# A change to a kernel

A Trainium2 kernel in raw Bass. Each change is traced through the code before it is run; then its result is given, and at the end why.

## The inputs

From the reference program:

~~~python
kernel_name = 'mk_prb_d1_jaxref_r4_2a484f'
_drawn_inputs = setup_inputs
def setup_inputs(seed: int=0):
    np.random.seed(seed)
    _w = jnp.asarray
    def _L0_attn_setup():
        import jax, jax.numpy as jnp
        import numpy as np
        N_HEADS = 16
        D_MODEL = 256
        SEQ_LEN = 512
        BATCH = 4
        key = jax.random.key(seed)
        k1, k2, k3 = jax.random.split(key, 3)
        std = 1.0 / np.sqrt(D_MODEL)
        x = jax.random.normal(k1, (BATCH, SEQ_LEN, D_MODEL), dtype=jnp.float32)
        w_qkv = std * jax.random.normal(k2, (D_MODEL, 3 * D_MODEL), dtype=jnp.float32)
        w_o = std * jax.random.normal(k3, (D_MODEL, D_MODEL), dtype=jnp.float32)
        return {'x': x, 'w_qkv': w_qkv, 'w_o': w_o}
    _L0_attn_in = _L0_attn_setup()
    def _L0_ffn_setup():
        import jax, jax.numpy as jnp
        import numpy as np
        B, T, C, E, K, CAP, H = (8, 512, 256, 8, 2, 1024, 1024)
        key = jax.random.key(seed)
        ks = jax.random.split(key, 6)
        s = 0.02
        return {'x': jax.random.normal(ks[0], (B, T, C), jnp.float32), 'rw1': s * jax.random.normal(ks[1], (C, H), jnp.float32), 'rb1': jnp.zeros((H,), jnp.float32), 'rw2': s * jax.random.normal(ks[2], (H, E), jnp.float32), 'rb2': jnp.zeros((E,), jnp.float32), 'ew1': s * jax.random.normal(ks[3], (E, C, H), jnp.float32), 'eb1': jnp.zeros((E, H), jnp.float32), 'ew2': s * jax.random.normal(ks[4], (E, H, C), jnp.float32), 'eb2': jnp.zeros((E, C), jnp.float32)}
    _L0_ffn_in = _L0_ffn_setup()
    _d = {'L0_attn_x': _L0_attn_in['x'], 'L0_attn_w_qkv': _L0_attn_in['w_qkv'], 'L0_attn_w_o': _L0_attn_in['w_o'], 'L0_ffn_rw1': _L0_ffn_in['rw1'], 'L0_ffn_rb1': _L0_ffn_in['rb1'], 'L0_ffn_rw2': _L0_ffn_in['rw2'], 'L0_ffn_rb2': _L0_ffn_in['rb2'], 'L0_ffn_ew1': _L0_ffn_in['ew1'], 'L0_ffn_eb1': _L0_ffn_in['eb1'], 'L0_ffn_ew2': _L0_ffn_in['ew2'], 'L0_ffn_eb2': _L0_ffn_in['eb2']}
    _x0 = _d['L0_attn_x']
    _d['L0_attn_x'] = jax.random.normal(jax.random.fold_in(jax.random.key(seed), 1), (8, 1024, 256), dtype=_x0.dtype)
    del _x0
    return _d
def setup_inputs(seed=0):
    import zlib
    import numpy as np
    out = dict(_drawn_inputs(seed))
    spreads = {'L0_ffn_rb1': (0.0, 0.1),
     'L0_ffn_rb2': (0.0, 0.1),
     'L0_ffn_eb1': (0.0, 0.423),
     'L0_ffn_eb2': (0.0, 0.1)}
    factors = {}
    for name, (base, spread) in spreads.items():
        noise = np.random.default_rng([zlib.crc32(name.encode()), seed]).standard_normal(out[name].shape)
        drawn = base * np.exp(spread * noise) if base else spread * noise
        out[name] = jnp.asarray(drawn.astype(out[name].dtype))
    for name, factor in factors.items():
        out[name] = (out[name] * factor).astype(out[name].dtype)
    return out
~~~

## The kernel

This version passes the check below. Parts that the changes do not touch are left out, as marked.

~~~python
import struct
from contextlib import ExitStack
import concourse.bass as bass
from concourse import mybir
F32 = mybir.dt.float32
F32R = mybir.dt.float32r
BF16 = mybir.dt.bfloat16
U32 = mybir.dt.uint32
I32 = mybir.dt.int32
ALU = mybir.AluOpType
ACT = mybir.ActivationFunctionType
AX = mybir.AxisListType.X
P = 128
BIG = 1.0e30
# ... lines 15 to 21 left out
def layer_kernel(nc, x, w_qkv, w_o, rw1, rb1, rw2, rb2, ew1, eb1, ew2, eb2, out):
    B, T, C = x.shape
    N = B * T
    H = rw1.shape[1]
# ... lines 26 to 30 left out
    BLK = 512
    TB = BLK // P
    HG = 4
    NG = NH // HG
    U = B * NG
    KT = T // P
    NT = len(TERMS_Q)
    KR = NT * DH
    ROW = 272
    TOKC, PVC = C, C + 4
    CH = 256
    PB = 4
    NB = N // BLK
    assert (C, H, E, T, B) == (256, 1024, 8, 1024, 8) and N // BLK == 2 * B
# ... lines 45 to 47 left out
    vhd = nc.dram_tensor("v_ones", (B, NG, P, KT, HG * 32), F32).ap()
    outf = out.rearrange("b t d -> (b t) d")
    ctx = ExitStack()
    with ctx:
        def sb(name, shape, dt=F32, stack=ctx):
            return stack.enter_context(nc.sbuf_tensor(name, shape, dt))
        def sem(name):
            return ctx.enter_context(nc.semaphore(name))
        ident = sb("ident", [P, P])
        causal = sb("causal", [P, 512], BF16)
        before = sb("before", [P, P], BF16)
# ... lines 59 to 64 left out
        qs = [sb(f"qs{i}", [P, 2, HG, 512], BF16) for i in range(2)]
        ks = [sb(f"ks{i}", [P, 2, HG, 512], BF16) for i in range(4)]
        wstage = sb("wstage", [P, 2048])
        mxA = [sb(f"mxA{i}", [P, HG, 4]) for i in range(2)]
        mxB = [sb(f"mxB{i}", [P, HG, 4, 2]) for i in range(2)]
        mxBr = sb("mxBr", [P, HG * 4])
        mparts = [sb(f"mparts{i}", [16, MROWS, P], BF16) for i in range(2)]
        banks = [ctx.enter_context(nc.psum_tensor(f"bank{i}", [P, 512], F32)) for i in range(8)]
# ... lines 73 to 90 left out
        fill = sb("fill", [P, 8, ROW], F32, p1)
        xn = [sb(f"xn{i}", [P, TB, ROW], F32, p1) for i in range(2)]
        xn += [fill[:, TB * i:TB * (i + 1), :] for i in range(2)]
# ... lines 94 to 107 left out
        slots = [sb(f"slot{i}", [P, 2 * TB], U32, p1) for i in range(PB)]
        p1.close()
        p2 = ctx
        vh = [sb(f"vh{i}", [P, KT, HG, 32], F32, p2) for i in range(2)]
        qs += [sb("qs2", [P, 2, HG, 512], BF16, p2)]
        w1h = sb("w1h", [P, 2048], F32R, p2)
        w1l = sb("w1l", [P, 2048], F32R, p2)
        pt = [sb(f"pt{i}", [P, HG, 512], F32, p2) for i in range(2)]
        qs += [sb("qs3", [P, 2, HG, 512], BF16, p2)]
        att = [sb(f"att{i}", [P, 512], F32, p2) for i in range(2)]
        attc = sb("attc", [P, KC, T], F32, p2)
        atth = sb("atth", [P, KC, T], F32R, p2)
        attl = sb("attl", [P, KC, T], F32R, p2)
        den = sb("den", [P, 512], F32, p2)
# ... lines 122 to 168 left out
        lt_done = sem("logit_parts_read")
# ... lines 170 to 172 left out
        p_read = sem("places_read")
# ... lines 174 to 186 left out
        mp_ready = sem("max_parts_ready")
        m_rows = [sem("max_rows_early"), sem("max_rows_late")]
        s2_ready = sem("s2_ready")
        exp_done = sem("exp_done")
        masked = sem("exps_masked")
        av_done = sem("av_done")
        den_ready = sem("den_ready")
# ... lines 194 to 198 left out
        f_act = sem("f_act")
        f_dve = sem("f_dve")
        dhi_done = sem("dispatched_hi_done")
        tok_done = sem("token_rows_copied")
        h_hi = sem("h_hi_done")
        h_split = sem("h_split")
        w1_ld, w2_ld = sem("w1_loaded"), sem("w2_loaded")
        w1_hi, w2_hi = sem("w1_hi"), sem("w2_hi")
        w1_split, w2_split = sem("w1_split"), sem("w2_split")
        eb_ready = sem("expert_bias_ready")
        eb2_ld = sem("eb2_loaded")
        xd_ready = [sem(f"xd_ready{i}") for i in range(2)]
        eo_ready = sem("expert_rows_ready")
        added = sem("rows_added")
        ringG = banks[0:4]
        bT = banks[4:6]
        bL, bR = banks[6], banks[7]
        ACT_M, DVE_M = (0, 1, 2, 3, 4, 5, 6, 7), ()
        GA, GD = len(ACT_M) + 2, len(DVE_M) + 4
        def g_end(g):
            if g < 8:
                return ("A", ACT_M.index(g)) if g in ACT_M else ("D", DVE_M.index(g))
            return ("A", len(ACT_M) + g - 8) if g < 10 else ("D", len(DVE_M) + g - 10)
        def g_value(n, g):
            if g < 0:
                n, g = n - 1, g + 14
            who, k = g_end(g)
            return (g_act, (n + 2) * GA + k + 1) if who == "A" else (g_dve, (n + 2) * GD + k + 1)
# ... lines 227 to 252 stand in the diff
        ADD = {uk: n for n, uk in enumerate(ADDS)}
        def add_done(n):
            return 16 + 16 * (n + 1)
        STEP2 = [(0, k) for k in range(4)] + [(1, k) for k in range(8)]
        STEP1 = [(q, 0) for q in range(4)] + [(4, 0), (4, 1), (5, 0), (6, 0), (7, 1), (7, 0), (6, 1), (5, 1)]
        NS = 12
        DIAG = [s for s, (c, kt) in enumerate(STEP2) if P * kt >= 512 * c]
        APART = 1000
        WORK = {"P": 4, "T": 4, "M": 1, "H": 12, "S": 24, "W": 12}
        def widths(slot):
            s, j = slot // HG, slot % HG
            qt, kc = STEP1[s]
# ... lines 265 to 271 stand in the diff
            parts = parts_of(u)
            total = sum(WORK[k[0]] for k in parts)
            own, others = [], []
            for slot in range(NS * HG):
                n2, n1, av = widths(slot)
                if u == U - 1:
                    n1 = 0
                own.append((n2 + n1 + 4 * av) / 256)
                vec = 0.5 + 2.9 * n1 / 256 + (4.5 if ATT0 <= slot < ATT0 + 4 or (u and ATT1 <= slot < ATT1 + 4) else 0)
# ... lines 281 to 287 stand in the diff
                        for slot, (o, w) in enumerate(zip(others, own))]
                if sum(fill) >= total:
                    break
                level += 0.02
            extra = sum(fill) - total
            for slot in reversed(range(NS * HG)):
                cut = min(extra, fill[slot], 1)
# ... lines 295 to 309 stand in the diff
                    room -= n
                    if done == WORK[parts[k][0]]:
                        ends[parts[k]] = slot
                        k, done = k + 1, 0
                slots.append(got)
            assert k == len(parts)
            return slots, ends
        SCHEDULE = [schedule(u) for u in range(U)]
        def slices(u, slot):
            return SCHEDULE[u][0][slot]
        def after(u, slot, kinds, lag):
            return [k for k, z in SCHEDULE[u][1].items() if k[0] in kinds and slot == z + lag]
        def unended(u, kinds, lag):
            return [k for k, z in SCHEDULE[u][1].items() if k[0] in kinds and NS * HG <= z + lag]
        def att_value(b, gg, c):
            return 4 * b + {(0, 0): 1, (0, 1): 2, (1, 0): 3, (1, 1): 4}[gg, c]
        EARLY = list(range(6, 14))
        def early_chunks(n, pair):
            return [6 * EARLY.index(n) + 2 * pair + i for i in range(2)] if n in EARLY else []
        def wq_given(k, s):
            w = wqs[:, k, :]
            if s < 2:
                return w.rearrange("p (g j s d) -> p s g d j", s=3, d=DH, j=HG)[:, s, :, :, :]
            return w.rearrange("p (h s d) -> p h s d", s=3, d=DH)[:, :, 2, :]
        def wq_part(w, k, s):
            w = w[:, k, C * s:C * (s + 1)]
            return w.rearrange("p (g d j) -> p g d j", d=DH, j=HG) if s < 2 else w.rearrange("p (h d) -> p h d", d=DH)
        block = ctx.enter_context(nc.Block())
        @block.sync
        def _(sp):
# ... lines 340 to 356 left out
            for a in range(E):
                sp.dma_start(disp[a * CAP:(a + 1) * CAP, :].rearrange("(n p) r -> p n r", p=P),
                             fill[:, :, :]).then_inc(s_fill, 16)
            def load_stack(dst, which, terms, b, g, ready):
                for t, part in enumerate(terms):
                    sp.dma_start(dst[DH * t:DH * (t + 1), :, :, :].rearrange("r c j t -> r c (j t)"),
                                 qkd[b, which, part, :, HG * DH * g:HG * DH * (g + 1), :]
                                 .rearrange("c (d j) t -> d c (j t)", d=DH)).then_inc(ready, 16)
            def load_v(b, g, buf):
                sp.dma_start(vh[buf][:, :, :, :], vhd[b, g, :, :, :]).then_inc(v_ready[buf], 16)
# ... lines 367 to 375 left out
            def store_max(u, h, g):
                sp.wait_ge(mp_ready, 1 + 2 * u + h + 1)
# ... lines 378 to 381 left out
            def loads(i, p):
                n = 2 * i + p
                sp.wait_ge(ln_done, n + 2)
                if n + 2 < NB:
# ... lines 386 to 388 left out
            def stores(i, p):
# ... lines 390 to 392 left out
                for g in range(NG):
                    sp.dma_start(vhd[i, g, :, TB * p:TB * (p + 1), :],
                                 vst[:, :, HG * g:HG * (g + 1), :].rearrange("p t j e -> p t (j e)")
# ... lines 396 to 400 left out
            for n in range(NB):
# ... lines 402 to 414 left out
                if n == NB - 2:
                    store_max(0, 0, 0)
            for k in range(4):
                sp.wait_ge(q_stored[k], 16 + 16 * NB)
            sp.wait_ge(v_stored, 16 + 16 * 4 * NB)
# ... lines 420 to 422 left out
            def pack(u, c):
# ... lines 424 to 428 left out
                for j in range(HG):
                    row = DH * (HG * (g % 2) + j)
                    sp.dma_start(attc[row:row + DH, g // 2, 512 * c:512 * (c + 1)], att[c][32 * j:32 * j + DH, :]
                                 ).then_inc(att_moved[c], 16)
            for u in range(U):
                b, g = u // NG, u % NG
                store_max(u, 1, g)
                if u + 1 < U:
                    sp.wait_ge(av_done, 2 + NS * u)
# ... lines 438 to 440 left out
                if u + 2 < U:
# ... lines 442 to 444 left out
                if u == 0:
                    for i in range(PB):
                        sp.wait_ge(scat[i], 16 + 128 * (NB // PB))
                    load_disp(0, 0)
                if 0 < u < U - 1:
                    s, v = f_end(chunk_use(u))
                    sp.wait_ge(s, v)
                if u + 1 < U:
                    load_disp(u + 1, (u + 1) % 2)
                if g == 0:
                    if u:
                        s, v = f_end(USE[(u - 1, "S1")])
# ... lines 457 to 466 left out
                if u + 1 < U:
# ... lines 468 to 471 left out
            pack(U - 1, 1)
# ... lines 473 to 475 left out
            for i in range(2):
                sp.wait_ge(v_ready[i], 16 * U // 2)
                sp.wait_ge(xd_ready[i], 16 * U // 2)
            sp.wait_ge(w2_ld, 16 * B)
            sp.wait_ge(m_rows[0], 16 * MROWS * (U + 1))
            for c in range(2):
                sp.wait_ge(att_moved[c], 64 * (U + 1))
        @block.gpsimd
        def _(pool):
            pool.sem_inc(split_done, 4)
            nc.gpsimd.memset(ident[:, :], 0.0)
# ... lines 487 to 498 left out
            nc.gpsimd.affine_select(out=ident[:, :], in_=ident[:, :], compare_op=ALU.not_equal, fill=1.0, base=0,
                                    pattern=[[-1, P]], channel_multiplier=1)
            nc.gpsimd.affine_select(out=causal[:, 512 - P:512], in_=causal[:, 512 - P:512], compare_op=ALU.is_ge,
                                    fill=-BIG, base=0, pattern=[[-1, P]], channel_multiplier=1)
            nc.gpsimd.affine_select(out=before[:, :], in_=before[:, :], compare_op=ALU.is_gt, fill=0.0, base=0,
                                    pattern=[[1, P]], channel_multiplier=-1)
            for j in range(4):
                nc.gpsimd.affine_select(out=sum4[:, :], in_=sum4[:, :], compare_op=ALU.not_equal, fill=1.0,
# ... lines 507 to 514 left out
            for a, (lo, hi) in zip((*scat, added), ((0, 16), (16, 32), (32, 48), (48, 64), (64, 128))):
                pool.dma_start(spare[lo:hi, 0:P], ident[lo:hi, :]).then_inc(a, 16)
            fi = fill[:, :, :].bitcast(I32)
            nc.gpsimd.memset(fill[:, :, :], 0.0).then_inc(c_fill, 1)
# ... lines 519 to 540 left out
            def scatter(n, k):
                p = n % PB
                for t in range(TB):
                    nc.gpsimd.indirect_dma_start(
                        out=disp, out_offset=bass.IndirectOffsetOnAxis(
                            ap=slots[p][:, TB * k + t:TB * k + t + 1], axis=0),
# ... lines 547 to 549 left out
            def low_w(e, i, hi_sem, done, wh, wl):
                pool.wait_ge(hi_sem, 4 * e + i + 1)
                q = slice(512 * i, 512 * (i + 1))
                nc.gpsimd.tensor_tensor(wl[:, q], wstage[:, q], wh[:, q].bitcast(F32), ALU.subtract).then_inc(done, 1)
            def mask(u, s):
                pool.wait_ge(exp_done, 2 + 48 * u + 4 * s + 4)
                settled()
                nc.gpsimd.affine_select(out=pt[s % 2][:, :, 0:P], in_=pt[s % 2][:, :, 0:P], compare_op=ALU.is_ge,
                                        fill=0.0, base=0, pattern=[[0, HG], [1, P]], channel_multiplier=-1
# ... lines 559 to 569 left out
            def part(u, k):
# ... lines 571 to 584 left out
                if k[0] == "W":
                    r = int(k[1])
                    s, v = f_end(USE[(u, k)])
                    pool.wait_ge(s, v)
                    settled()
                    add_wo((u - 1) // NG if u == U else u // NG - 1, r, add_done(ADD[(u, k)] - 1))
            for n in range(NB):
                if n + 2 < NB:
# ... lines 593 to 595 left out
                if n == NB - 1:
# ... lines 597 to 604 left out
            for u in range(U):
                b, g = u // NG, u % NG
                for slot in range(NS * HG):
                    if slot % HG == HG - 1 and slot // HG in DIAG:
                        mask(u, slot // HG)
# ... lines 610 to 618 left out
                    w = slot - SCHEDULE[u][1]["H3"] - 4
# ... lines 620 to 629 left out
            for r in range(4):
                if r == 2:
                    low_att(B - 1, 1, 1)
                part(U, f"W{r}")
            pool.wait_ge(added, add_done(len(ADDS) - 1))
        @block.scalar
        def _(act):
# ... lines 637 to 641 left out
            def high(k, n, q):
                act.wait_ge(xT_ready, n + 1)
                nc.scalar.activation(xTh[q][:, k, :], bT[k][:, :], ACT.Copy).then_inc(hi_done, 1)
# ... lines 645 to 657 left out
            for i in range(NB // PB):
                for p in range(PB):
# ... lines 660 to 664 left out
                    if n + 1 < NB:
# ... lines 666 to 673 left out
                    def first(k):
                        act.wait_ge(q_stored[k], 16 * (n + 1))
                        act.wait_ge(g_ready, 14 * n + 10 + k + 1)
                        nc.scalar.activation(qst[k][:, 0, :], ringG[(14 * p + 10 + k) % 4][:, :], ACT.Copy
                                             ).then_inc(b1_done, 1)
                    def second(k):
                        s, v = g_value(n, 10 + k)
                        act.wait_ge(s, v)
                        nc.scalar.activation(qst[k][:, 1, :], res[k][:, :], ACT.Copy).then_inc(b2_done, 1)
                    first(0)
                    first(1)
                    second(0)
                    second(1)
                    first(2)
                    first(3)
                    act.wait_ge(gap_ready, n + 1)
                    nc.scalar.activation(one["egap"][:, :], one["gap"][:, :], ACT.Exp).then_inc(e_done, 1)
                    if n == NB - 1:
                        act.wait_ge(g_ready, 14 * n + 8)
                        for w in range(4):
                            high_w(0, w, w1_ld, w1_hi, w1h)
                    second(2)
                    second(3)
            act.sem_inc(exp_done, 2)
            RS = 1.0 / float(C) ** 0.5
            def exps(u, s, j):
                c, kt = STEP2[s]
                nq = 512 * (c + 1) - max(P * kt, 512 * c)
# ... lines 702 to 708 stand in the diff
                                     ).then_inc(dhi_done, 1)
            def part(u, k):
                b = u // NG
                if k in ("P", "T"):
                    act.wait_ge(f_ready, f_full(u, k))
                    high_chunk(f_bank(u, k))
                if k[0] == "H":
                    r = int(k[1])
                    act.wait_ge(eb_ready, b + 1)
                    act.wait_ge(h_split, 4 * u + r + 1)
                    act.wait_ge(f_ready, f_full(u, k))
                    for m in range(2):
                        o = nc.scalar.activation(hf[r % 2][:, m, :], f_bank(u, k)[:, CH * m:CH * (m + 1)], ACT.Relu,
                                                 bias=ebias[:, 2 * r + m:2 * r + m + 1])
                    o.then_inc(f_act, 1)
                if k[0] == "W":
                    r = int(k[1])
                    n = [i for i, (v, kk) in enumerate(ADDS) if kk in (f"W{r}", f"W{(r + 2) % 4}") and i < ADD[(u, k)]]
                    act.wait_ge(added, add_done(n[-1]) if n else add_done(-1))
                    act.wait_ge(f_ready, f_full(u, k))
                    nc.scalar.activation(wob[r % 2][:, :, :], f_bank(u, k)[:, :].rearrange("p (t c) -> p t c", t=2),
                                         ACT.Copy).then_inc(f_act, 1)
            def high_att(b, gg, c, moved):
                act.wait_ge(att_moved[c], moved)
                q = slice(512 * c, 512 * (c + 1))
                nc.scalar.activation(atth[:, gg, q], attc[:, gg, q], ACT.Copy).then_inc(att_hi, 1)
            def high_h(u, k):
                r = int(k[1])
                s, v = f_end(USE[(u, k)])
                act.wait_ge(s, v)
                nc.scalar.activation(hh[:, 2 * r:2 * r + 2, :], hf[r % 2][:, :, :], ACT.Copy).then_inc(h_hi, 1)
            for u in range(U):
                b, g = u // NG, u % NG
                for slot in range(NS * HG):
                    exps(u, slot // HG, slot % HG)
# ... lines 744 to 747 left out
                    w = slot - SCHEDULE[u][1]["H3"] - 3
                    if g == NG - 1 and b + 1 < B and 0 <= w < 4:
                        if w == 0:
                            act.wait_ge(f_ready, f_full(u, "H3"))
                        high_w(b + 1, w, w1_ld, w1_hi, w1h)
                    w2_at = 32 if u == 0 else 4
                    if g == 0 and 0 <= slot - w2_at < 4:
                        if u == 0 and slot == w2_at:
                            act.wait_ge(v_stored, 16 + 64 * NB)
                            for k in range(4):
                                act.wait_ge(q_stored[k], 16 + 16 * NB)
# ... lines 759 to 769 left out
            for r in range(4):
                if r == 2:
                    high_att(B - 1, 1, 1, 64 + 64 * U)
                part(U, f"W{r}")
        @block.vector
        def _(dve):
# ... lines 776 to 782 left out
            dve.sem_inc(lt_done, 1)
            dve.sem_inc(p_read, 1)
            dve.sem_inc(s1_max, APART + 2)
            dve.sem_inc(att_done, 2)
            dve.sem_inc(mp_ready, 1)
            dve.sem_inc(den_ready, 3)
# ... lines 789 to 813 left out
            def low(k, n, q):
                dve.wait_ge(hi_done, 2 * n + k + 1)
                nc.vector.tensor_tensor(xTl[q][:, k, :], bT[k][:, :], xTh[q][:, k, :].bitcast(F32), ALU.subtract
# ... lines 817 to 845 left out
            def choice(n):
# ... lines 847 to 850 left out
                for k, (lg, top, f, oh) in enumerate((("lg", "top0", "f0", "oh0"), ("lg2", "top1", "f1", "oh1"))):
# ... lines 852 to 855 left out
                    link(nc.vector.tensor_reduce(one[top][:, :], S_[lg][:, :, :], AX, ALU.max))
                    link(nc.vector.tensor_tensor(S_["eq"][:, :, :], S_[lg][:, :, :], bc(one[top][:, :]), ALU.is_equal))
# ... lines 858 to 876 left out
            def positions(n):
                q = n % PB
                dve.wait_ge(p_ready, n + 1)
                pos = bR[:, 64:64 + TB * E].rearrange("p (t e) -> p t e", e=E)
                link(nc.vector.tensor_reduce(msum[:, :], m8[:, :, :].rearrange("p t e -> p e t"), AX, ALU.add))
                nc.vector.tensor_tensor(carry[:, :], carry[:, :], msum[:, :], ALU.add)
                nc.vector.tensor_scalar(S_["over"][:, :, :], pos, float(CAP), float(1 << 20), ALU.is_ge, ALU.mult)
                link(nc.vector.tensor_tensor(S_["place"][:, :, :], pos, S_["slotbase"][:, :, :], ALU.add))
                nc.vector.tensor_tensor(S_["cand"][:, :, :], S_["place"][:, :, :], S_["over"][:, :, :], ALU.add
                                        ).then_inc(p_read, 1)
                dve.wait_ge(p_read, n + 2)
                for k in range(2):
                    o = nc.vector.tensor_tensor(S_[f"sel{k}"][:, :, :], S_[f"oh{k}"][:, :, :], S_["cand"][:, :, :], ALU.mult)
                    if k == 1:
                        link(o)
                for k in range(2):
                    o = nc.vector.tensor_reduce(slotf[q][:, k, :], S_[f"sel{k}"][:, :, :], AX, ALU.add)
                link(o)
                nc.vector.tensor_copy(slots[q][:, :], slotf[q][:, :, :].rearrange("p k t -> p (k t)")
                                      ).then_inc(slot_ready, 1)
            def reduce(u, s, j, par, pair):
                qt, kc = STEP1[s]
                nk = 512 if kc < qt // 4 else P * (qt % 4 + 1)
                dve.wait_ge(s1_ready, 48 * u + 4 * s + j + 1)
                dst = mxA[par][:, j, qt:qt + 1] if qt < 4 else mxB[par][:, j, qt - 4, kc:kc + 1]
                bank = pair[j % 2][:, 0:nk]
                if kc == qt // 4:
                    dve.sem_inc(dve_passed, 1)
                    nc.vector.tensor_tensor_reduce(bank, bank, causal[:, 512 - nk:512], 1.0, LOWEST, ALU.add, ALU.max,
# ... lines 906 to 916 stand in the diff
                                               ).then_inc(mp_ready, 1)
            def late_max(u, par):
                dve.wait_ge(s1_max, APART + 2 + 48 * (u + 1))
                nc.vector.tensor_reduce(mxBr[:, :], mxB[par][:, :, :, :].rearrange("p j t k -> p (j t) k"), AX, ALU.max
                                        ).then_inc(mb_ready, 1)
            def early(n, pair):
                for i in early_chunks(n, pair):
                    reduce(0, i // HG, i % HG, 0, bT)
            for n in range(NB):
                if n:
                    rest(n - 1, 2)
                    rest(n - 1, 3)
                    weights(n - 1)
                if n + 1 < NB:
                    q, times = (n + 1) % PB, (n + 1) // PB
                    normalize(n + 1, (n + 1) % 2, q, 16 + 128 * times)
                if n:
                    positions(n - 1)
                early(n, 0)
                if n + 1 < NB:
                    for c in range(KC):
                        low(c, n + 1, (n + 1) % 2)
                if n + 2 < NB:
                    statistics(n + 2, n % 2, n // 2 + 2)
                early(n, 1)
                dve.wait_ge(l_ready, n + 1)
                nc.vector.tensor_copy(ltp[:, :], bL[:, :]).then_inc(lt_done, 1)
# ... lines 944 to 950 stand in the diff
            rest(NB - 1, 3)
            weights(NB - 1)
            positions(NB - 1)
            def attend(u, g, c, stage):
                D = 3 * (2 * u + c) + 3
                cells = den[:, :].rearrange("p (n r) -> p n r", r=32)
# ... lines 957 to 963 stand in the diff
                if stage == 2:
                    dve.wait_ge(den_ready, D + 2)
                    nc.vector.tensor_tensor(cells[:, :, 0:DH], cells[:, :, 0:DH],
                                            rsum[:, :].rearrange("p (n a) -> p n a", a=1).to_broadcast([P, 16, DH]),
                                            ALU.mult).then_inc(den_ready, 1)
                if stage == 3:
                    dve.wait_ge(den_ready, D + 3)
                    dve.wait_ge(att_moved[c], 64 + 64 * u)
                    nc.vector.transpose(att[c][:, :], den[:, :]).then_inc(att_done, 1)
            def chunk_rows(c):
                i, e = c % 2, c // NG
                dve.wait_ge(xd_ready[i], 16 * (c // 2 + 1))
                nc.vector.tensor_copy(tok[i][:, :], xd[i][:, :, TOKC].bitcast(U32))
                nc.vector.tensor_copy(wgt[i][:, :].rearrange("p (s a) -> p s a", a=1), xd[i][:, :, e + PVC:e + PVC + 1]
                                      ).then_inc(tok_done, 1)
            def low_chunk(bank):
                return nc.vector.tensor_tensor(dTl[:, :, :], bank[:, :].rearrange("p (k n) -> p k n", k=KC),
                                               dTh[:, :, :].bitcast(F32), ALU.subtract)
            def part(u, k):
                b, g = u // NG, u % NG
                if k in ("P", "T"):
                    c = u + 1 if k == "T" else 0
                    if c > 1:
                        dve.wait_ge(added, add_done(ADD[(c - 2, "S1")]))
                    chunk_rows(c)
# ... lines 989 to 995 stand in the diff
                        dve.wait_ge(added, add_done(ADD[(u - 1, k)]))
                    dve.wait_ge(eb2_ld, 16 * (b + 1))
                    dve.wait_ge(f_ready, f_full(u, k))
                    nc.vector.tensor_tensor(eo[r][:, :], f_bank(u, k)[:, 0:C], eb2b[:, :], ALU.add).then_inc(f_dve, 1)
                    s, v = f_end(USE[(u, k)])
                    dve.wait_ge(s, v)
                    nc.vector.tensor_scalar(eo[r][:, :], eo[r][:, :], wgt[u % 2][:, r:r + 1], None, ALU.mult
                                            ).then_inc(eo_ready, 1)
            for u in range(U):
                b, g = u // NG, u % NG
                for slot in range(NS * HG):
                    if g == 0 and slot == (30 if u == 0 else 0):
                        nc.vector.tensor_copy(ebias[:, :], biasT[:, b * MH:(b + 1) * MH]).then_inc(eb_ready, 1)
                        dve.wait_ge(eb_ready, b + 1)
                    if u + 1 < U:
                        reduce(u + 1, slot // HG, slot % HG, (u + 1) % 2, bS1)
                    for k in after(u, slot, "PTSM", 1):
                        part(u, k)
                    if ATT0 <= slot < ATT0 + 4:
                        attend(u, g, 0, slot - ATT0)
                    if u and ATT1 <= slot < ATT1 + 4:
                        attend(u - 1, (u - 1) % NG, 1, slot - ATT1)
                for k in unended(u, "PTS", 1):
                    part(u, k)
                if u + 1 < U:
                    dve.wait_ge(mt_ready, 2 * u + 2)
                    late_max(u + 1, (u + 1) % 2)
            for st in range(4):
                attend(U - 1, NG - 1, 1, st)
        @block.tensor
        def _(pe):
            mm = nc.tensor.matmul
            def pass3(dst, ah, al, bh, bl, t, first, last):
                a, b = ((ah, bh), (ah, bl), (al, bh))[t]
                return mm(dst, a, b, start=(first and t == 0), stop=(last and t == 2))
            def mm3(dst, ah, al, bh, bl, first, last):
                mm(dst, ah, bh, start=first, stop=False)
                mm(dst, ah, bl, start=False, stop=False)
                return mm(dst, al, bh, start=False, stop=last)
            def transposes(n, q):
                pe.wait_ge(ln_done, n + 2)
                for k in range(KC):
                    for t in range(TB):
                        o = nc.tensor.transpose(bT[k][:, P * t:P * (t + 1)], xn[q][:, t, P * k:P * (k + 1)], ident[:, :])
                o.then_inc(xT_ready, 1)
            def places(n):
                pe.wait_ge(m_ready, n + 1)
                pos = bR[:, 64:64 + TB * E]
                for t in range(TB):
                    d = pos[:, E * t:E * (t + 1)]
                    mm(d, before[:, :], m8[:, t, :], start=True, stop=False)
                    for tt in range(t):
                        mm(d, onesb[:, :], m8[:, tt, :], start=False, stop=False)
                    o = mm(d, onesb[:, :], carry[:, :], start=False, stop=True)
                o.then_inc(p_ready, 1)
            def s1_chunk(u, s, j, g, pair):
# ... lines 1052 to 1054 left out
                bank = pair[j % 2]
                o = mm(bank[:, 0:nk], qs[g][0:KR, qt // 4, j, P * (qt % 4):P * (qt % 4 + 1)], ks[g][0:KR, kc, j, 0:nk],
                       start=True, stop=True)
                o.then_inc(s1_ready, 1)
            def early(n, pair):
                for i in early_chunks(n, pair):
                    if i == 0:
                        pe.wait_ge(qk_ready[0], 192)
                    s1_chunk(0, i // HG, i % HG, 0, bT)
# ... lines 1064 to 1066 left out
            nc.tensor.transpose(bL[:, 0:9 * MH], brow[:, :], ident[0:9 * MH, 0:9 * MH]).then_inc(c_bias, 1)
            pe.wait_ge(rw1_lo, 1)
            pe.wait_ge(c_bias, 2)
            for i in range(NB // PB):
                for p in range(PB):
# ... lines 1072 to 1078 left out
                    for m in range(MH):
                        if m == 4:
                            early(n, 0)
                        dst = free(m)
                        for k in range(KC):
                            o = mm3(dst[:, :], rw1h[:, k, P * m:P * (m + 1)], rw1l[:, k, P * m:P * (m + 1)],
                                    xh[:, k, :], xl[:, k, :], k == 0, k == KC - 1)
                        o.then_inc(g_ready, 1)
                        if m == 1 and n:
                            places(n - 1)
                    if n + 1 < NB:
                        if n in EARLY:
                            pe.wait_ge(s1_max, APART + 2 + early_chunks(n, 0)[1] + 1)
                        transposes(n + 1, (p + 1) % PB)
                    pe.wait_ge(wq_lo, KC)
                    for h in range(2):
                        dst = free(8 + h)
                        for t in range(2):
                            ts = slice(P * (2 * h + t), P * (2 * h + t + 1))
                            for k in range(KC):
                                o = mm3(dst[:, C * t:C * (t + 1)], xh[:, k, ts], xl[:, k, ts],
                                        wqh[:, k, 2 * C:3 * C], wql[:, k, 2 * C:3 * C], k == 0, k == KC - 1)
                        o.then_inc(g_ready, 1)
                    if n in EARLY:
                        pe.wait_ge(lo_done, 2 * n + 4)
                        early(n, 1)
                    for g in (6, 7):
                        s, v = g_value(n, g)
                        pe.wait_ge(s, v)
                    pe.wait_ge(lt_done, n + 1)
                    for r in range(2):
                        for j in range(4):
                            o = mm(bL[32 * j:32 * j + 32, :], rw2p[:, 4 * r + j, :], hT[:, 4 * r + j, :],
                                   start=(r == 0), stop=(r == 1), tile_position=(0, 32 * j), skip_group_check=True)
                    o.then_inc(l_ready, 1)
                    early(n, 2)
# ... lines 1115 to 1121 stand in the diff
                        for c in range(KC):
                            o = mm3(dst[:, :], wqh[:, c, P * k:P * (k + 1)], wql[:, c, P * k:P * (k + 1)],
                                    xh[:, c, :], xl[:, c, :], c == 0, c == KC - 1)
                        o.then_inc(g_ready, 1)
                    qk_tile(0)
                    pe.wait_ge(lt_done, n + 2)
                    pe.wait_ge(p_read, n + 1)
                    for t in range(TB):
                        o = mm(bR[:, E * t:E * (t + 1)], ltp[:, P * t:P * (t + 1)], sum4[:, :], start=True, stop=True)
                    o.then_inc(s_ready, 1)
                    qk_tile(1)
                    qk_tile(2)
                    qk_tile(3)
            pe.sem_inc(av_done, 2)
            def s2_chunk(u, s, j, g):
# ... lines 1137 to 1144 stand in the diff
                o.then_inc(s2_ready, 1)
            def av_step(u, s, g):
                c, kt = STEP2[s]
                q0 = max(P * kt, 512 * c)
                nq = 512 * (c + 1) - q0
                if s in DIAG:
                    pe.wait_ge(masked, len(DIAG) * u + DIAG.index(s) + 1)
# ... lines 1152 to 1163 stand in the diff
                c, st = i // 2, i % 2
                return nc.tensor.transpose(dst[:, CH * c + P * st:CH * c + P * (st + 1)],
                                           xd[buf][:, st, P * c:P * (c + 1)], ident[:, :])
            def wo_pass(dst, r, i):
                t, gg, n = i // 6, i // 3 % 2, i % 3
                ts = slice(P * (2 * r + t), P * (2 * r + t + 1))
                return pass3(dst[:, C * t:C * (t + 1)], atth[:, gg, ts], attl[:, gg, ts], woh[:, gg, :], wol[:, gg, :],
# ... lines 1171 to 1187 stand in the diff
                            pe.wait_ge(w1_split, 4 * (b + 1))
                        s, v = f_end(chunk_use(u))
                        pe.wait_ge(s, v)
                    if k == "S0" and g == 0:
# ... lines 1192 to 1206 stand in the diff
                    elif k == "M0":
                        o = nc.tensor.transpose(dst[0:16, 0:P], mxA[(u + 1) % 2][:, :, :].rearrange("p j t -> p (j t)"),
                                                ident[:, :])
                    elif k == "M1":
                        o = nc.tensor.transpose(dst[0:16, 0:P], mxBr[:, :], ident[:, :])
                    elif k[0] == "H":
                        h, c, t = i // 6, i // 3 % 2, i % 3
                        m = 2 * r + h
                        w = slice(H * c + P * m, H * c + P * (m + 1))
                        o = pass3(dst[:, CH * h:CH * (h + 1)], w1h[:, w], w1l[:, w], dTh[:, c, :], dTl[:, c, :],
                                  t, c == 0, c == KC - 1)
                    elif k[0] == "S":
                        m, t = i // 3, i % 3
                        if k == "S0" and i % 6 == 0:
                            pe.wait_ge(h_split, 2 + 4 * u + m // 2 + 1)
                        ss = slice(P * r, P * (r + 1))
                        w = slice(C * m, C * (m + 1))
                        o = pass3(dst[:, 0:C], hh[:, m, ss], hl[:, m, ss], w2h[:, w], w2l[:, w], t, m == 0, m == MH - 1)
                    else:
                        o = wo_pass(dst, r, i)
                if hi == WORK[k[0]]:
                    o.then_inc(mt_ready if k[0] == "M" else f_ready, 1)
            pe.wait_ge(g_act, (NB + 2) * GA)
            pe.wait_ge(g_dve, (NB + 2) * GD)
            for u in range(U):
                b, g = u // NG, u % NG
                g1 = (u + 1) % NG
                if u + 1 < U:
                    pe.wait_ge(qk_ready[g1], 192 * ((u + 1) // NG + 1))
                pe.wait_ge(v_ready[g % 2], 16 * (2 * b + g // 2 + 1))
                pe.wait_ge(m_rows[0], 16 * MROWS * (u + 2))
                for slot in range(NS * HG):
                    s, j = slot // HG, slot % HG
                    if slot == 4 * HG:
                        pe.wait_ge(m_rows[1], 16 * MROWS * (u + 2))
                    s2_chunk(u, s, j, g)
                    if u + 1 < U:
                        s1_chunk(u + 1, s, j, g1, bS1)
                    if u == 0 and slot == 0:
                        places(NB - 1)
                    if j == 3 and s > 0:
                        av_step(u, s - 1, g)
                    if slot == 1 and u:
                        av_step(u - 1, NS - 1, (u - 1) % NG)
                    for k, lo, hi in slices(u, slot):
                        part(u, k, lo, hi)
            av_step(U - 1, NS - 1, NG - 1)
            for r in range(4):
                part(U, f"W{r}", 0, WORK["W"])
_INS = ['L0_attn_x', 'L0_attn_w_qkv', 'L0_attn_w_o', 'L0_ffn_rw1', 'L0_ffn_rb1', 'L0_ffn_rw2', 'L0_ffn_rb2',
        'L0_ffn_ew1', 'L0_ffn_eb1', 'L0_ffn_ew2', 'L0_ffn_eb2']
_OUTS = [((8, 1024, 256), 'float32')]
def kernel(**inputs):
# ... lines 1260 to 1274 left out
    got = tuple(r.results[0][f"out_{i}_dram"] for i in range(len(_OUTS)))
    return got[0]
~~~

## The check

Each version is built for the chip and then run in the instruction-level simulator with its race detector on. The run must end, and the outputs must be finite and agree with the reference within bounds. A version can fail by a data race, a semaphore race, a deadlock, NaN or inf, wrong values, a read of memory that it has not written, or a refusal by the build. The simulator fills memory that was never written with NaN and refuses most reads of bytes that still belong to an earlier tile.

## Change 1, to the kernel above

~~~diff
--- before.py
+++ after.py
@@ -227,26 +227,31 @@
         WO_AT = [["W0"], ["W1", "W2"], ["W3"], []]
         def parts_of(u):
             b, g = u // NG, u % NG
-            first = ["P"] if u == 0 else []
             wo = WO_AT[g] if b else []
             nxt = ["T"] if u + 1 < U else []
-            return first + ["H0", "H1", "H2", "H3"] + wo + ["S0"] + nxt + ["S1"]
+            top = ["M0"] if u + 1 < U else []
+            if u == 0:
+                return ["M1", "M0", "P", "H0", "H1", "H2", "H3", "S0", "T", "S1"]
+            return ["H0", "M1", "H1", "H2", "H3"] + wo + top + ["S0"] + nxt + ["S1"]
         USES = [(u, k) for u in range(U) for k in parts_of(u)] + [(U, f"W{r}") for r in range(4)]
         USE = {uk: n for n, uk in enumerate(USES)}
         def by_act(k):
             return k[0] in "HW"
         def f_end(n):
-            mine = by_act(USES[n][1])
-            count = sum(by_act(k) == mine for _, k in USES[:n + 1])
+            u, k = USES[n]
+            if k[0] == "M":
+                return mp_ready, 1 + 2 * u + (1 if k == "M1" else 2) + 1
+            mine = by_act(k)
+            count = sum(by_act(kk) == mine and kk[0] != "M" for _, kk in USES[:n + 1])
             return (f_act, count) if mine else (f_dve, count)
         def f_full(u, k):
-            return USE[(u, k)] + 1
+            return sum(kk[0] != "M" for _, kk in USES[:USE[(u, k)] + 1])
         def chunk_use(u):
             return USE[(u - 1, "T")] if u else USE[(0, "P")]
         ringF = banks[6:8]
         bS1 = banks[0:2]
-        bS2 = banks[2:4]
-        bAV = banks[4:6]
+        bS2 = banks[2:5]
+        bAV = banks[5]
         def f_bank(u, k):
             return ringF[USE[(u, k)] % 2]
         ADDS = [uk for uk in USES if uk[1][0] in "SW"]
@@ -265,7 +270,6 @@
             n2 = [512 * (c_ + 1) - max(P * k_, 512 * c_) for c_, k_ in STEP2]
             return n2[s], 512 if kc < qt // 4 else P * (qt % 4 + 1), n2[s - 1] if s and j == HG - 1 else 0
         ATT0, ATT1 = 20, 4
-        M_AT = {"M1": 1, "M0": 25}
         FFN0 = 35
         def plan(u):
             g = u % NG
@@ -281,7 +285,7 @@
                 others.append(max(vec, 0.8 + 2.2 * n2 / 256))
             first = FFN0 if u == 0 else 0
             if u == 0:
-                total -= WORK["P"]
+                total -= WORK["P"] + 2 * WORK["M"]
             level = 0.0
             while True:
                 fill = [max(0, round(max(o, level) - w)) if slot >= first else 0
@@ -295,15 +299,21 @@
                 fill[slot] -= cut
                 extra -= cut
             if u == 0:
+                fill[1] += WORK["M"]
+                fill[25] += WORK["M"]
                 fill[FFN0 - 2] += WORK["P"]
             return parts, fill
         def schedule(u):
             parts, fill = plan(u)
-            m_at = {k: a for k, a in M_AT.items() if k == "M1" or u + 1 < U}
-            slots, ends, k, done = [], dict(m_at), 0, 0
+            slots, ends, k, done = [], {}, 0, 0
             for slot, room in enumerate(fill):
-                got = [(m, 0, 1) for m, a in m_at.items() if a == slot]
+                got = []
+                if slot == NS * HG - 1:
+                    room = 1000
                 while room and k < len(parts):
+                    if done == 0 and slot < NS * HG - 1:
+                        if k >= 2 and slot < ends[parts[k - 2]] + 2 or parts[k] == "M0" and slot < 18:
+                            break
                     n = min(room, WORK[parts[k][0]] - done)
                     got.append((parts[k], done, done + n))
                     done += n
@@ -702,7 +712,7 @@
                 if j == 0:
                     act.wait_ge(av_done, NS * u + s + 1)
                 act.wait_ge(s2_ready, 48 * u + 4 * s + j + 1)
-                nc.scalar.activation(pt[s % 2][:, j, 0:nq], bS2[j % 2][:, 0:nq], ACT.Exp, scale=RS
+                nc.scalar.activation(pt[s % 2][:, j, 0:nq], bS2[(4 * s + j) % 3][:, 0:nq], ACT.Exp, scale=RS
                                      ).then_inc(exp_done, 1)
             def high_chunk(bank):
                 nc.scalar.activation(dTh[:, :, :], bank[:, :].rearrange("p (k n) -> p k n", k=KC), ACT.Copy
@@ -906,11 +916,11 @@
                                                    accum_out=dst).then_inc(s1_max, 1)
                 else:
                     nc.vector.tensor_reduce(dst, bank, AX, ALU.max).then_inc(s1_max, 1)
-            def max_parts(u, h):
+            def max_parts(u, h, bank):
                 M = 2 * u + h
                 dve.wait_ge(mt_ready, M + 1)
                 dve.wait_ge(m_rows[h], 16 * MROWS * (u + 1))
-                top = bAV[0][0:16, 0:P]
+                top = bank[0:16, 0:P]
                 nc.vector.tensor_scalar(mparts[h][:, 0, :], top, -1.0, None, ALU.mult).then_inc(mp_step, 1)
                 dve.wait_ge(mp_step, M + 1)
                 nc.vector.scalar_tensor_tensor(mparts[h][:, 1, :], top, -1.0, mparts[h][:, 0, :], ALU.mult, ALU.subtract
@@ -944,7 +954,7 @@
                 early(n, 2)
                 if n == NB - 2:
                     late_max(0, 0)
-                    max_parts(0, 0)
+                    max_parts(0, 0, bT[0])
                 rest(n, 0)
                 choice(n)
             rest(NB - 1, 2)
@@ -957,7 +967,7 @@
                 if stage == 0:
                     dve.wait_ge(av_done, 2 + NS * u + (4 if c == 0 else 12))
                     dve.wait_ge(att_done, 2 * u + c + 2)
-                    nc.vector.transpose(den[:, :], bAV[c][:, :]).then_inc(den_ready, 1)
+                    nc.vector.transpose(den[:, :], bAV[:, :]).then_inc(den_ready, 1)
                 if stage == 1:
                     dve.wait_ge(den_ready, D + 1)
                     nc.vector.reciprocal(rsum[:, :], cells[:, :, DH]).then_inc(den_ready, 1)
@@ -989,7 +999,7 @@
                     dve.wait_ge(dhi_done, c + 1)
                     low_chunk(f_bank(u, k)).then_inc(f_dve, 1)
                 if k[0] == "M":
-                    max_parts(u if k == "M1" else u + 1, k == "M1")
+                    max_parts(u if k == "M1" else u + 1, k == "M1", f_bank(u, k))
                 if k[0] == "S":
                     r = int(k[1])
                     if u:
@@ -1115,7 +1125,7 @@
                     if n == NB - 2:
                         pe.wait_ge(lo_done, 2 * n + 4)
                         pe.wait_ge(s1_max, APART + 2 + NS * HG)
-                        nc.tensor.transpose(bAV[0][0:16, 0:P], mxA[0][:, :, :].rearrange("p j t -> p (j t)"), ident[:, :]
+                        nc.tensor.transpose(bT[0][0:16, 0:P], mxA[0][:, :, :].rearrange("p j t -> p (j t)"), ident[:, :]
                                             ).then_inc(mt_ready, 1)
                     def qk_tile(k):
                         dst = free(10 + k)
@@ -1137,8 +1147,9 @@
                 c, kt = STEP2[s]
                 q0 = max(P * kt, 512 * c)
                 nq = 512 * (c + 1) - q0
-                pe.wait_ge(exp_done, 48 * u + 4 * s + j + 1)
-                bank = bS2[j % 2]
+                if u or s or j:
+                    pe.wait_ge(exp_done, 48 * u + 4 * s + j)
+                bank = bS2[(4 * s + j) % 3]
                 o = mm(bank[:, 0:nq], ks[g][0:KR + MROWS, kt // 4, j, P * (kt % 4):P * (kt % 4 + 1)],
                        qs[g][0:KR + MROWS, c, j, q0 - 512 * c:512],
                        start=True, stop=True)
@@ -1152,12 +1163,9 @@
                 else:
                     pe.wait_ge(exp_done, 2 + 48 * u + 4 * s + 4)
                 if kt == 0:
-                    if c == 0:
-                        pe.wait_ge(mp_ready, 1 + 2 * u + 2)
-                    else:
-                        pe.wait_ge(den_ready, 6 * u + 1)
+                    pe.wait_ge(den_ready, 6 * u + 1 if c == 0 else 6 * u + 4)
                 for j in range(HG):
-                    o = mm(bAV[c][32 * j:32 * j + 32, q0 - 512 * c:512], vh[g % 2][:, kt, j, :], pt[s % 2][:, j, 0:nq],
+                    o = mm(bAV[32 * j:32 * j + 32, q0 - 512 * c:512], vh[g % 2][:, kt, j, :], pt[s % 2][:, j, 0:nq],
                            start=(kt == 0), stop=True, tile_position=(0, 32 * j), skip_group_check=True)
                 o.then_inc(av_done, 1)
             def chunk_transpose(dst, buf, i):
@@ -1171,17 +1179,15 @@
                              n, gg == 0, gg == KC - 1)
             def part(u, k, lo, hi):
                 b, g = u // NG, u % NG
-                dst = bAV[0] if k[0] == "M" else f_bank(u, k)
+                dst = f_bank(u, k)
                 r = int(k[1]) if len(k) > 1 else 0
                 if lo == 0:
                     if k in ("P", "T"):
                         c = u + 1 if k == "T" else 0
                         pe.wait_ge(xd_ready[c % 2], 16 * (c // 2 + 1))
                     if k == "M1":
-                        pe.wait_ge(mp_ready, 1 + 2 * u + 1)
                         pe.wait_ge(mb_ready, u + 1)
                     if k == "M0":
-                        pe.wait_ge(den_ready, 6 * u + 4)
                         pe.wait_ge(s1_max, APART + 2 + 48 * (u + 1) + 16)
                     if k == "H0":
                         if g == 0:
@@ -1192,15 +1198,14 @@
                         pe.wait_ge(w2_split, 4 * (b + 1))
                     if k in ("W0", "W2"):
                         pe.wait_ge(att_split, att_value((u - 1) // NG if u == U else b - 1, 1, r // 2))
-                    if k[0] != "M":
-                        n = USE[(u, k)]
-                        if n >= 2:
-                            s, v = f_end(n - 2)
-                            pe.wait_ge(s, v)
-                        elif n == 0:
-                            pe.wait_ge(lt_done, NB + 1)
-                        else:
-                            pe.wait_ge(p_read, NB + 1)
+                    n = USE[(u, k)]
+                    if n >= 2:
+                        s, v = f_end(n - 2)
+                        pe.wait_ge(s, v)
+                    elif n == 0:
+                        pe.wait_ge(lt_done, NB + 1)
+                    else:
+                        pe.wait_ge(p_read, NB + 1)
                 for i in range(lo, hi):
                     if k in ("P", "T"):
                         o = chunk_transpose(dst, (u + 1) % 2 if k == "T" else 0, i)
~~~

### Trace

1. Hunks in order.
 - `parts_of`: M0 and M1 become parts of the FFN ring. `f_end` gets an `mp_ready` case, and `f_full` leaves M out.
 - `bS2` = banks 2, 3, 4. `bAV` = bank 5 alone.
 - `M_AT` is removed. `plan` puts M work into slots 1 and 25 for u=0. `schedule` gains break rules and a flush at slot 47.
 - `exps` and `s2_chunk` index S2 with `(4*s+j)%3`. The `exp_done` wait is one lower and is skipped for the first chunk.
 - `max_parts` takes a bank: `bT[0]` in phase 1, `f_bank` later. `attend` reads `bAV`.
 - `av_step` has new `den_ready` thresholds.
 - PE `part`: M uses `f_bank` and the ring wait, and the old `mp_ready` wait of M1 and `den_ready` wait of M0 are gone.

2. Does the three-bank S2 ring free each bank? Number the chunks i = 48u+4s+j. Since 48%3=0, the bank is i%3 across units. Reusing it needs exp i-3, which makes `exp_done` = 2+(i-3)+1 = i. The wait is `48*u + 4*s + j` = i. At i=3 it asks 3, the first real exp; at i=100 it asks 100. At i=1 and 2 the initial `sem_inc(exp_done, 2)` is enough. The reader waits `s2_ready` i+1. Closed by `pe.wait_ge(exp_done, 48 * u + 4 * s + j)`.

3. Are banks 2, 3 and 4 free for chunks 0, 1 and 2 of u=0? Banks 2 and 3 are `ringG`, drained by `g_act` and `g_dve` at (NB+2)*GA and (NB+2)*GD. Bank 4 is `bT[0]`, last used by the phase-1 M0. Its read is covered by `pe.wait_ge(m_rows[0], 16 * MROWS * (u + 2))`: the row store waits `mp_ready` 2, which follows `max_parts(0, 0, bT[0])`. The earlier reads for block 15 are covered by `lo_done` 2n+4 at n=14. Closed.

4. Is the single AV bank 5 safe? `den_ready` starts at 3. Stage 0 of `attend(u,c)` raises it to 6u+3c+4. AV for c=0 of u must follow stage 0 of (u-1,1), which is 6u+1; c=1 must follow (u,0), which is 6u+4. The code waits exactly these. At u=0, c=0 asks 1 and passes. Bank 5 was `bT[1]`, whose last reads were covered by `lo_done` and by `s1_max` for the 48 early chunks. Accumulation starts anew with `start=(kt == 0)` over 512 columns in both halves, in separate 32-partition quadrants. The Trainium skill ties the clear to bank × quadrant, so the four heads do not disturb each other.

5. Can that wait deadlock? `av_step(u,4)` is issued at slot 23. DVE runs stage 0 of (u,0) at slot 20 after AV step 3, issued at slot 19. `av_step(u,0)` is at slot 7; stage 0 of (u-1,1) is at slot 4 and needs `av_step(u-1,11)`, issued at slot 1. DVE's reductions up to slots 20 and 4 use S1 chunks already issued. No cycle. Exp at (s,0) waits AV step s-2, issued at slot 4s-1, before its S2 chunk; the weaker S2 wait adds no cycle.

6. Do the M counts agree? `mp_ready` starts at 1. phase-1 M0 makes it 2, `max_parts(u,1)` 2u+3, `max_parts(u+1,0)` 2u+4. `f_end` gives 1+2u+1+1 and 1+2u+2+1: the same. `f_ready` is raised by all parts but M, which `f_full` counts. `f_dve` leaves M out as well. `mt_ready` keeps the order M1(u), M0(u), as `max_parts` expects with M+1.

7. Ring predecessors for u>0, order H0, M1, H1, H2, H3, wo, M0, S0, T, S1. H0 waits T(u-1), M1 waits S1(u-1), H1 waits H0, H2 waits M1. S0 waits the part before M0, T waits M0, S1 waits S0. Each is the former user of the same bank, so the deleted M waits are replaced. For u=0, n=0 is M1 on bank 6 under `lt_done` NB+1, and n=1 is M0 on bank 7 under `p_read` NB+1. `places(NB - 1)` at slot 0 precedes M0 at slot 25. `mxBr` is rewritten only after `mt_ready` 2u+2, which is M1(u).

8. Does M1 come before PE's `m_rows[1]` wait at slot 16? DVE handles M1 one slot later, so its end must be at most 14. For u>0, slot 0 has own = (512+128)/256 = 2.5 and the other bound is at least 0.8+4.4 = 5.2, so fill is at least about 3. H0 with 12 units ends near slot 3, and slots 4 to 7 carry the ATT1 term. M1 falls near slot 4. For U-1, own is 2 and fill 3, the same place. Its `mb_ready` u+1 comes from `late_max` at the end of DVE's loop u-1, which asks only `s1_max` and an earlier M1.

9. Is M0 placed legally? It starts at slot 18 or later; chunk 15 of u+1 was reduced at DVE slot 15. `unended(u, "PTS", 1)` omits M, so would M0 at slot 47 be lost? For u=0 it is at 25. For the W-heavy units about 73 of 126 units precede it, near the middle, with 52 units after it. It stays well before 47, so `after(u, slot, "PTSM", 1)` catches it.

10. The u=0 schedule by hand. P is at 33. Own costs from slot 35 on sum to about 60 and 100 units must fit, so the level is near 12.3: fills about 0; 9,9,9,1; 10,10,10,4; 11,11,10,6. H0 ends at 37, H1 at 38, H2 at 41, H3 at 42. S0 runs in slots 43 to 45, T ends at 46, S1 is flushed at 47.
 S0 wants H3's split at i=18, in slot 45, three slots after H3's end. The former order gives H3 end 41 and i=18 in slot 44, also three. H2: 41 to 44, against 40 to 43. The handlers' lags are in left-out lines, but the distances have not shrunk.

11. Does flushing S1 at slot 47 lock? PE issues S2 and S1 chunk 47 before parts, so ACT and DVE pass slot 47. S1 waits S0's `f_dve`; S0 ended at 45, so DVE does it at 46. For other units a late S0 or T is taken by `unended` on DVE. `assert k == len(parts)` holds by the room of 1000.

12. Do the weight slots keyed to H3 still fit? For g=3 about 49 units end with H3, at 2 or more per slot on average, so near slot 20; w=3 on ACT needs H3's end at 41 or less, and Pool's last slice at 37 or less. Closed by a wide margin.

13. Weighing: no fault found. The riskiest new access is PE writing AV half 1 into bank 5, which DVE has just transposed out; `6 * u + 4` closes it. What remains is the rebuilt schedule against the handler lags in left-out lines. A deadlock there would be the likeliest failure; the forecast is a pass.

Verdict before the run: it passes the check (chance of passing: 84 in 100).

### Result

The version passed the check.

## Why change 1 passed

A near version deadlocked:

~~~text
DeadlockException: Deadlock detected!
simulate(): machine quiescent with 6 timeline(s) still parked — deadlock:
  Core 0: PE waits for DVE, DVE waits for PE.
  Core 0: PE is stuck at I-21329 (EventSemaphore, just before kernel.py:1208): s1_max (Sem161) is 1304 and must be >= 1306. DVE I-31929 (ISA, kernel.py:910) would add 1, but comes 2 instructions after I-12065, where DVE is stuck; 1233 more instructions would add to it.
[cut]
~~~

From that version to this one:

~~~diff
--- before.py
+++ after.py
@@ -233,5 +233,5 @@
             if u == 0:
                 return ["M1", "M0", "P", "H0", "H1", "H2", "H3", "S0", "T", "S1"]
-            return ["H0", "M1", "H1", "H2", "H3"] + top + wo + ["S0"] + nxt + ["S1"]
+            return ["H0", "M1", "H1", "H2", "H3"] + wo + top + ["S0"] + nxt + ["S1"]
         USES = [(u, k) for u in range(U) for k in parts_of(u)] + [(U, f"W{r}") for r in range(4)]
         USE = {uk: n for n, uk in enumerate(USES)}
@@ -309,5 +309,10 @@
             for slot, room in enumerate(fill):
                 got = []
+                if slot == NS * HG - 1:
+                    room = 1000
                 while room and k < len(parts):
+                    if done == 0 and slot < NS * HG - 1:
+                        if k >= 2 and slot < ends[parts[k - 2]] + 2 or parts[k] == "M0" and slot < 18:
+                            break
                     n = min(room, WORK[parts[k][0]] - done)
                     got.append((parts[k], done, done + n))
~~~

The easiest place to break was M0, now placed by the schedule. PE's M0 waits `s1_max` at `APART + 2 + 48 * (u + 1) + 16`, that is, until 16 maxima of unit u+1 are reduced. PE issues one such chunk per slot, before that slot's parts, so M0 cannot stand before slot 15 without waiting for chunks that PE itself has yet to issue. The rule comes from the code: each engine runs its own instructions in order.

The near version's message shows this. 1306 = 1000 + 2 + 48·6 + 16, so u is 5. 1304 means that chunks 0 to 13 were reduced. PE therefore likely sat in M0 at slot 13, and DVE likely in the `s1_ready` wait of chunk 14, which PE issues at slot 14.

There `top` came before `wo`, so only 49 units preceded M0. Now `wo + top` puts 73 before it in unit 5, and `parts[k] == "M0" and slot < 18` forbids a slot before 18 in every unit after the first that has an M0. Unit 0 has M0 fixed at slot 25. At slot 18 or later, PE has already issued chunks 0 to 15, and DVE can reduce them. The near diff also adds the ends-plus-two gap and the flush at slot 47. What each would prevent alone is not run.

On a chip. No chip run of this version is shown, and a pass in the simulator leaves that open.

The trace in hindsight. The forecast was right. Step 9 decided it: "It starts at slot 18 or later; chunk 15 of u+1 was reduced at DVE slot 15". Its 73 of 126 units recounts correctly for the units with two W parts, and the slots of unit 0 in step 10 recount too. Step 9 did not say that an earlier M0 would deadlock PE against DVE; the near run shows it. Step 12's "near slot 20" is an estimate that no run shows. Step 10 left the handler lags of `h_split` to left-out lines; the pass settles that doubt, and step 13's about the rebuilt schedule, for the simulator only.

To carry over. When a computed schedule may move a part that waits on another engine's count, work out the earliest slot at which the issuing engine has already issued everything that the count needs, and check the placement in every unit that has the part.
